# A change to a kernel

A Trainium2 kernel in raw Bass. Each change is traced through the code before it is run; then its result is given, and at the end why.

## The inputs

From the reference program:

~~~python
kernel_name = 'mk_adj_preln_d4_adj_r2_37c2c0'
~~~

The reference program's inputs, by name, type and shape:

~~~text
x: float32 [4096, 128]
adj: float32 [4096, 4096]
L0_gnn_W: float32 [128, 128]
L0_gnn_b: float32 [128]
L1_gnn_inlayer2: float32 [4096, 256]
L1_gnn_W1: float32 [128, 256]
L1_gnn_w2: float32 [128]
L1_gnn_b2: float32 []
L1_gnn_w3: float32 [128]
L1_gnn_b3: float32 []
L2_gnn_weight: float32 [128, 128]
L3_gnn_embed: float32 [128, 128]
L3_gnn_layer: float32 [256, 128]
L3_gnn_embed_bias: float32 [128]
L3_gnn_layer_bias: float32 [128]
~~~

## The kernel

This version passes the check below. Parts that the changes do not touch are left out, as marked.

~~~python
import itertools
from contextlib import ExitStack
import concourse.bass as bass
from concourse import mybir
F32 = mybir.dt.float32
F32R = mybir.dt.float32r
BF16 = mybir.dt.bfloat16
ALU = mybir.AluOpType
ACT = mybir.ActivationFunctionType
AX = mybir.AxisListType
P = 128
N = 4096
F = 128
TILES = N // P
R4 = 4
ROWS = R4 * P
BLOCKS = N // ROWS
QUARTERS = 4
QCOLS = N // QUARTERS
QT = QCOLS // P
HALF = N // 2
LAG = 3
BUFS = 4
STEPS = BLOCKS * TILES
TAKE_SUMS, STAGE, WEIGH = 3, 4, 5
TURN_H, EMBED_H, TAKE_PQ2, LOGS2, DOT2, TANH2, MOBIUS2, LOGS2B, LATE2 = 18, 20, 22, 21, 24, 28, 33, 39, 44
TAKE_PQ3, TANH3, W3, LOGS3, TANH3B, MOBIUS3 = 6, 11, 22, 15, 33, 39
LN_EPS = 1e-5
DEG_EPS = 1e-8
H_EPS = 1e-7
MAX_TANH = 1.0 - 1e-6
MASKED = -1e9
SLOPE = 0.01
SPARES = 12
ORDER0 = [0] + list(range(BLOCKS - 1, 0, -1))
RUNS = [(b, 0, R4 * b) for b in range(1, BLOCKS)] + [(b, R4 * b, TILES) for b in ORDER0]
BELOW = BLOCKS - 1
RUN_START = [sum(j2 - j1 for _, j1, j2 in RUNS[:r]) for r in range(len(RUNS) + 1)]
UNITS0 = [(b, c) for b in ORDER0 for c in range(R4 * b // QT, QUARTERS)]
L0_USES = len(UNITS0) // QUARTERS
POST0_STEPS = 11
POST0 = []
for _o in range(BLOCKS):
    POST0.append(max(RUN_START[BELOW + _o + 1] - RUN_START[BELOW] + LAG + 4, POST0[-1] + POST0_STEPS if POST0 else 0))
GROUPS = TILES // R4
ESTEPS = TILES * GROUPS
def build(nc, x_d, adj_d, w0_d, b0_d, in2_d, w1_d, w2_d, b2_d, w3_d, b3_d, wg2_d, emb_d, lay_d, eb_d, lb_d, out_d):
    ctx = ExitStack()
    with ctx:
        def sb(name, shape, dt=F32):
            return ctx.enter_context(nc.sbuf_tensor(name, shape, dt))
        def sem(name):
            return ctx.enter_context(nc.semaphore(name))
        X = sb("X", [P, TILES, F])
        H = sb("H", [P, TILES, F])
        YA = [sb("YA_hi", [P, TILES, F], F32R), sb("YA_lo", [P, TILES, F], F32R)]
        ring = sb("ring", [P, 4, N])
        quarter = [ring[:, c, :].rearrange("p (r m) -> p r m", r=R4) for c in range(QUARTERS)]
        xw = sb("xw", [P, R4, F])
        yw = sb("yw", [P, R4, F])
        hw = sb("hw", [P, R4, F])
        early = ExitStack()
        e_over = early.enter_context(nc.sbuf_tensor("e_over", [P, N], F32))
        early.close()
        early = ExitStack()
        ones = early.enter_context(nc.sbuf_tensor("ones", [P, P], F32))
        w2B = early.enter_context(nc.sbuf_tensor("w2B", [P, P], F32))
        u2B = early.enter_context(nc.sbuf_tensor("u2B", [P, 2 * F], F32))
        W1 = early.enter_context(nc.sbuf_tensor("W1", [P, 2 * F], F32))
        u3B = early.enter_context(nc.sbuf_tensor("u3B", [P, 2, P], F32))
        early.close()
        hv = sb("hv", [P, R4, F])
        tw = sb("tw", [P, R4, F])
        hT = tw[:, :, :].rearrange("p r n -> p (r n)")
        stage_hi = sb("stage_hi", [P, R4, F], F32R)
        stage_lo = sb("stage_lo", [P, R4, F], F32R)
        oT = [sb(f"oT{e}", [P, ROWS]) for e in range(2)]
        pq = sb("pq", [P, R4, 2 * F])
        sink = sb("sink", [P, R4, F], BF16)
        sink2 = sb("sink2", [P, R4, F], BF16)
        idf = sb("idf", [P, P])
        idr = sb("idr", [P, P], F32R)
        W0 = sb("W0", [P, F])
        W2 = sb("W2", [P, F])
        EL = sb("EL", [P, 2 * F])
        IL = sb("IL", [P, 2 * F])
        w23 = sb("w23", [P, 2])
        u23 = sb("u23", [P, 2, 2])
        b0B = sb("b0B", [P, F])
        eB = sb("eB", [P, F])
        lB = sb("lB", [P, F])
        b23 = sb("b23", [P, 2])
        y2 = sb("y2", [P, 2])
        nhalf = sb("nhalf", [P, TILES])
        half = sb("half", [P, R4])
# ... lines 96 to 102 left out
        nh2 = sb("nh2", [P, TILES])
        dpart = sb("dpart", [P, QUARTERS, R4])
        st = sb("st", [P, R4, 6])
        mv = sb("mv", [P, R4, 2])
# ... lines 107 to 130 left out
        in2T = early.enter_context(nc.sbuf_tensor("in2T", [P, 2, 2, ROWS], F32))
        products1 = early.enter_context(nc.sbuf_tensor("products1", [P, TILES // 2, 2 * F], BF16))
        early.close()
        early = ExitStack()
        ET = early.enter_context(nc.sbuf_tensor("ET", [P, BUFS, R4, P], F32))
        R = early.enter_context(nc.sbuf_tensor("R", [P, HALF], F32))
# ... lines 137 to 140 left out
        f2B = early.enter_context(nc.sbuf_tensor("f2B", [P, N], F32))
        e_beside = early.enter_context(nc.sbuf_tensor("e_beside", [P, N], F32))
        early.close()
        unwanted = e_beside[:, :].bitcast(BF16)
        LG = [e_beside[:, :], ring[:, 2, :], ring[:, 3, :], e_over[:, :]]
        YB = [sb("YB_hi", [P, TILES, F], F32R), sb("YB_lo", [P, TILES, F], F32R)]
        FEATURES = [YA, YA, YB]
        in2 = [H[:, :, :].rearrange("p (t k) f -> p t (k f)", k=2),
               e_beside[:, :].rearrange("p (t m) -> p t m", m=2 * F)]
        TP = [ctx.enter_context(nc.psum_tensor(f"TP{i}", [P, ROWS], F32)) for i in range(BUFS)]
        OT = [ctx.enter_context(nc.psum_tensor(f"OT{i}", [P, ROWS], F32)) for i in range(2)]
        PP = ctx.enter_context(nc.psum_tensor("PP", [P, 2, ROWS], F32))
        PQ = PP[:, :, :].rearrange("p a (r n) -> p (a r) n", n=2 * F)
        sums_in = sem("sums_in")
        consts_in = sem("consts_in")
        x_in = sem("x_in")
        in2_in = [sem(f"in2_in{i}") for i in range(4)]
# ... lines 158 to 172 left out
        f_copied = sem("f_copied")
        summed = sem("summed")
        summed_act = sem("summed_act")
        part_kept = sem("part_kept")
        deg_ready = sem("deg_ready")
# ... lines 178 to 189 left out
        yhi_ready = sem("yhi_ready")
# ... lines 191 to 215 left out
        hT_turned = sem("hT_turned")
        hT_ready = sem("hT_ready")
# ... lines 218 to 239 left out
        il_ready = sem("il_ready")
        x_final = sem("x_final")
        stored = sem("stored")
        block = ctx.enter_context(nc.Block())
        ROWTILE_USES = BLOCKS + L0_USES
        QUARTER_USES = [None,
                        [ROWTILE_USES + TILES // 2] * 2 + [ROWTILE_USES] * 2,
                        [ROWTILE_USES + BLOCKS + TILES // 2] * 2 + [ROWTILE_USES + BLOCKS] * 2]
        SUMS_DMAS, CONST_DMAS = 5, 8
        PER2 = 63
        PER3 = 47
        def tiles_of(t, s):
            return t[:, bass.ds(s * R4, R4), :]
        def cols_of(t, s):
            return t[:, bass.ds(s * R4, R4)]
        def per_row(t):
            return t.rearrange("p (r o) -> p r o", o=1).to_broadcast([P, R4, F])
        def per_col(t):
            return t.rearrange("p (o n) -> p o n", o=1).to_broadcast([P, R4, F])
        def spare_column(e):
            return (spare[:, e, i:i + 1] for i in itertools.cycle(range(SPARES)))
        def part_of(b):
            return H[:, b * R4:(b + 1) * R4, :].rearrange("p r n -> p (r n)")
        def run_of_block(s):
            return s - 1
        def column_blocks_below(s, c):
            return min(max(R4 * s - QT * c, 0), QT)
        def settle(carrier, s, value):
            eng, carry = carrier
            eng.wait_ge(s, value)
            if not isinstance(value, int):
                carry()
        def blocks_loop(eng, body):
            body(0, True)
            with eng.Fori(1, BLOCKS // 2) as q:
                body(q, False)
        @block.sync
        def _(sp):
            def load(s, c):
                sp.dma_start(quarter[c], adj_d[bass.ds(s * ROWS, ROWS), c * QCOLS:(c + 1) * QCOLS]
                             .rearrange("(r p) m -> p r m", p=P)).then_inc(adj_in[c], 16)
            def load_pass(base, after):
                for c in range(QUARTERS):
                    after(c)
                    load(0, c)
                with sp.Fori(1, BLOCKS) as s:
                    for c in range(QUARTERS):
                        sp.wait_ge(turned, s * TILES + (base - TILES + QT * (c + 1)))
                        load(s, c)
            def quarter_used(s, c):
                if s == 0:
                    sp.wait_ge(summed, c + 1)
                elif c % 2 == 0:
                    sp.wait_ge(summed, QUARTERS + (s - 1) * 2 + c // 2 + 1)
                else:
                    sp.wait_ge(summed_act, (s - 1) * 2 + c // 2 + 1)
                if column_blocks_below(s, c):
                    sp.wait_ge(turned, RUN_START[run_of_block(s)] + QT * c + column_blocks_below(s, c))
            for i in range(4):
                sp.dma_start(in2[i // 2][:, (i % 2) * 2 * R4:(i % 2 + 1) * 2 * R4, :],
                             in2_d[i * 2 * ROWS:(i + 1) * 2 * ROWS, :].rearrange("(t p) m -> p t m", p=P))\
                    .then_inc(in2_in[i], 16)
            for c in range(QUARTERS):
                load(0, c)
                if c == 1:
                    sp.dma_start(X[:, :, :], x_d.rearrange("(t p) f -> p t f", p=P)).then_inc(x_in, 16)
            for s in range(1, BLOCKS):
                for c in range(QUARTERS):
                    quarter_used(s - 1, c)
                    load(s, c)
            unit_end = [RUN_START[BELOW + ORDER0.index(b)] + QT * (c + 1) - R4 * b for b, c in UNITS0]
            for n, (b, c) in enumerate(UNITS0):
                slot = n % QUARTERS
                if n < QUARTERS:
                    quarter_used(BLOCKS - 1, slot)
                else:
                    sp.wait_ge(turned, unit_end[n - QUARTERS])
                first = max(b * ROWS - c * QCOLS, 0)
                sp.dma_start(quarter[slot][:, :, first:QCOLS],
                             adj_d[b * ROWS:(b + 1) * ROWS, c * QCOLS + first:(c + 1) * QCOLS]
                             .rearrange("(r p) m -> p r m", p=P)).then_inc(adj_in[slot], 16)
            for e in range(2):
                sp.wait_ge(turned, unit_end[len(UNITS0) - QUARTERS + e])
                sp.dma_start(ring[:, e, :], adj_d[e * P:(e + 1) * P, :]).then_inc(adj_in[e], 16)
            with sp.Fori(1, TILES // 2) as u:
                for e in range(2):
                    sp.wait_ge(multiplied, u * 4 + (2 * e - 2))
                    sp.dma_start(ring[:, e, :], adj_d[bass.ds(u * (2 * P) + e * P, P), :]).then_inc(adj_in[e], 16)
            def after_layer1(c):
                if c < 2:
                    sp.wait_ge(multiplied, 2 * (TILES - 2 + c + 1))
                else:
                    sp.wait_ge(et_turned, ESTEPS - GROUPS * (4 - c))
            load_pass(STEPS, after_layer1)
            load_pass(2 * STEPS, lambda c: sp.wait_ge(turned, 2 * STEPS - TILES + QT * (c + 1)))
            out_v = out_d.rearrange("(t p) f -> p t f", p=P)
            for s in range(BLOCKS):
                sp.wait_ge(x_final, s + 1)
                sp.dma_start(out_v[:, s * R4:(s + 1) * R4, :], X[:, s * R4:(s + 1) * R4, :]).then_inc(stored, 16)
            sp.wait_ge(stored, 16 * BLOCKS)
        @block.tensor
        def _(pe):
# ... lines 342 to 366 left out
            def turn(p, s, j):
                c = j // QT
                if j % QT == 0:
                    pe.wait_ge(adj_in[c], s * 16 + 16 * (QUARTER_USES[p][c] + 1))
                for r in range(R4):
                    mm = pe.transpose(TP[j % BUFS][:, r * P:(r + 1) * P],
                                      quarter[c][:, r, (j % QT) * P:(j % QT + 1) * P], idf[:, :])
                mm.then_inc(turned, 1)
            def product(p, s, e, j, first_block):
# ... lines 376 to 394 left out
            def weigh(p, s, e):
# ... lines 396 to 401 left out
                else:
                    if not (p == 1 and isinstance(s, int) and s == 0):
                        pe.wait_ge(pq_ready, s + (p - 1) * BLOCKS)
                for r in range(R4):
# ... lines 406 to 411 left out
            def turn_h(s):
                pe.wait_ge(hw_ready, s + 1)
                for r in range(R4):
                    mm = pe.transpose(PP[:, 1, r * P:(r + 1) * P], hw[:, r, :], idf[:, :])
                mm.then_inc(hT_turned, 1)
            def embed_h(s):
                pe.wait_ge(hT_ready, s + 1)
                for r in range(R4):
                    mm = pe.matmul(PQ[:, r, :], hT[:, r * P:(r + 1) * P], EL[:, :], start=True, stop=True)
                mm.then_inc(pq_done, 1)
            def stages(p, block_of, j):
                s, e = block_of
                if j == WEIGH:
                    weigh(p, s, e)
                if p == 1 and j == TURN_H:
                    turn_h(s)
                if p == 1 and j == EMBED_H:
                    embed_h(s)
            def gcn_pass(p):
                def body(q, first):
                    for k in range(2 * TILES):
                        e, j = divmod(k, TILES)
                        turn(p, q * 2 + e, j)
                        if k >= LAG:
                            e2, j2 = divmod(k - LAG, TILES)
                            product(p, q * 2 + e2, e2, j2, first and e2 == 0)
                        elif not first:
                            product(p, q * 2 - 1, 1, TILES + k - LAG, False)
                        elif p == 2:
                            product(1, BLOCKS - 1, 1, TILES + k - LAG, False)
                        if first and e == 0:
# ... lines 443 to 451 left out
            def turn0(k, r, j):
# ... lines 453 to 456 left out
                else:
                    slot, uses = UNITS0.index((b, c)) % QUARTERS, BLOCKS + UNITS0.index((b, c)) // QUARTERS
                if j % QT == 0 or j == j1:
                    pe.wait_ge(adj_in[slot], 16 * (uses + 1))
                for i in range(R4):
                    mm = pe.transpose(TP[k % BUFS][:, i * P:(i + 1) * P],
                                      quarter[slot][:, i, (j % QT) * P:(j % QT + 1) * P], idf[:, :])
                mm.then_inc(turned, 1)
            def product0(k, r, j):
                b, j1, j2 = RUNS[r]
                if j == j1:
                    if r < 2:
                        pe.wait_ge(f_copied, BLOCKS)
                    elif r < BELOW + 2:
                        pe.wait_ge(part_kept, r - 1)
                    else:
# ... lines 473 to 486 left out
            pe.wait_ge(ident_r, 1)
            pe.wait_ge(consts_in, 16 * CONST_DMAS)
            steps = [(r, j) for r, (_, j1, j2) in enumerate(RUNS) for j in range(j1, j2)]
            for k, (r, j) in enumerate(steps):
# ... lines 491 to 493 left out
                if k - RUN_START[BELOW] + 2 in POST0:
                    o = POST0.index(k - RUN_START[BELOW] + 2)
                    weigh(0, o, o % 2)
            for k in range(STEPS - LAG, STEPS):
                product0(k, *steps[k])
            weigh(0, BLOCKS - 1, (BLOCKS - 1) % 2)
            def turn_e(t, i, g):
                if g % (GROUPS // 2) == 0:
                    pe.wait_ge(exp_done, t * 2 + (g // (GROUPS // 2) + 1))
                for k in range(R4):
                    mm = pe.transpose(TP[g % BUFS][:, k * P:(k + 1) * P],
                                      LG[i % 4][:, (g * R4 + k) * P:(g * R4 + k + 1) * P], idf[:, :])
                mm.then_inc(et_turned, 1)
# ... lines 507 to 517 left out
                    mm = pe.matmul(OT[i // R4][:, r * P:(r + 1) * P], ET[:, g % BUFS, k, :], H[:, g * R4 + k, :],
                                   start=(g == 0 and k == 0), stop=(g == GROUPS - 1 and k == R4 - 1))
                mm.then_inc(et_used, 1)
            def attend(q, first):
                for i in range(2 * R4):
                    for g in range(GROUPS):
                        turn_e(q * 8 + i, i, g)
                        i2, g2 = (i, g - 2) if g >= 2 else (i - 1, g + GROUPS - 2)
                        if i2 >= 0:
                            product_e(q * 8 + i2, q * 2 + i2 // R4, i2, g2, first and i2 == 0, first)
                        elif not first:
                            product_e(q * 8 - 1, q * 2 - 1, 7, g2, False, False)
            blocks_loop(pe, attend)
            for g in range(GROUPS - 2, GROUPS):
                product_e(TILES - 1, BLOCKS - 1, 7, g, False, False)
            gcn_pass(1)
            gcn_pass(2)
        @block.scalar
        def _(act):
            act_spare = spare_column(0)
            act_carry = (act, lambda: act.activation(next(act_spare), nhalf[:, 0:1], ACT.Copy))
            column, row = (lambda d: d.rearrange("(n a) -> n a", a=1)), (lambda d: d.rearrange("(a n) -> a n", a=1))
            for dst, src in ((W1, w1_d), (w23[:, 0:1], column(w2_d)), (w23[:, 1:2], column(w3_d)),
                             (b23[:, 0:1], row(b2_d).to_broadcast([P, 1])),
                             (b23[:, 1:2], row(b3_d).to_broadcast([P, 1]))):
                act.dma_start(dst[:, :], src).then_inc(sums_in, 16)
            for dst, src in ((W0, w0_d), (W2, wg2_d), (EL[:, 0:F], emb_d), (EL[:, F:2 * F], lay_d[0:F, :]),
                             (IL[:, F:2 * F], lay_d[F:2 * F, :]), (b0B, row(b0_d).to_broadcast([P, F])),
                             (eB, row(eb_d).to_broadcast([P, F])), (lB, row(lb_d).to_broadcast([P, F]))):
                act.dma_start(dst[:, :], src).then_inc(consts_in, 16)
            act.wait_ge(ident, 2)
            act.activation(idr[:, :], idf[:, :], ACT.Copy).then_inc(ident_r, 1)
            act.wait_ge(consts, 5)
            act.wait_ge(sums_in, 16 * SUMS_DMAS)
            act.activation(w2B[:, :], ones[:, :], ACT.Copy, scale=w23[:, 0:1]).then_inc(w2_spread, 1)
            act.wait_ge(u_done, 1)
            act.activation(u2B[:, :], PP[:, 0, 0:2 * F], ACT.Copy).then_inc(u2_copied, 1)
            act.activation(u23[:, :, :].rearrange("p a b -> p (a b)"), PP[:, 1, 0:4], ACT.Copy).then_inc(u_copied, 1)
            act.wait_ge(u_copied, 1)
            act.wait_ge(consts, 5)
            act.activation(u3B[:, 0, :], ones[:, :], ACT.Copy, scale=u23[:, 0, 1:2])
            act.activation(u3B[:, 1, :], ones[:, :], ACT.Copy, scale=u23[:, 1, 1:2]).then_inc(u_spread, 1)
            for s in range(BLOCKS):
                e = s % 2
                for k in range(2):
                    act.wait_ge(in2_turned, s * 2 + (k + 1))
                    act.activation(in2T[:, e, k, :], TP[2 * e + k][:, :], ACT.Copy).then_inc(in2_copied, 1)
                act.wait_ge(f_done, s + 1)
                act.activation(f2B[:, s * ROWS:(s + 1) * ROWS], OT[e][:, :], ACT.Identity, bias=b23[:, 1:2])\
                   .then_inc(f_copied, 1)
            act.wait_ge(consts_in, 16 * CONST_DMAS)
            act.activation(sink[:, 0, :], eB[:, :], ACT.Square, accum_out=y2[:, 0:1]).then_inc(y2_done, 1)
            act.wait_ge(y2_done, 1)
            act.activation(sink[:, 1, :], lB[:, :], ACT.Square, accum_out=y2[:, 1:2]).then_inc(y2_done, 1)
            def row_sum(s, c, r):
                if c == 1 and r == 0:
                    act.wait_ge(deg_ready, s)
                if r == 0:
                    act.wait_ge(adj_in[c], 16 * (s + 1))
                n = (c // 2) * R4 + r
                ins = act.activation(unwanted[:, n * QCOLS:(n + 1) * QCOLS], quarter[c][:, r, :], ACT.Copy,
                                     accum_out=dpart[:, c, r:r + 1])
                if r == R4 - 1:
                    ins.then_inc(summed_act, 1)
            def split_hi0(k):
                act.wait_ge(turned, k + 1)
                if k < BUFS:
                    act.wait_ge(f_done, BLOCKS)
                else:
                    act.wait_ge(spent, k - BUFS + 1)
                act.activation(hi[:, k % BUFS, :], TP[k % BUFS][:, :], ACT.Copy).then_inc(hi_done, 1)
            def keep_part(r):
                act.wait_ge(spent, RUN_START[r + 1])
                act.activation(part_of(RUNS[r][0]), OT[r % 2][:, :], ACT.Copy).then_inc(part_kept, 1)
            def bend(t, i, c):
                half_of = slice(c * HALF, (c + 1) * HALF)
                act.activation(LG[i % 4][:, half_of], f2B[:, half_of], ACT.Relu, bias=mf1[:, bass.ds(t, 1)],
                               scale=SLOPE - 1.0).then_inc(bent, 1)
            act.wait_ge(mf1_ready, 1)
            for s in range(1, BLOCKS):
                r = run_of_block(s)
                for c in range(QUARTERS):
                    for i in range(QT):
                        if i < column_blocks_below(s, c):
                            split_hi0(RUN_START[r] + c * QT + i)
                        if r and c * QT + i == LAG:
                            keep_part(r - 1)
                        if c % 2 and i % 2:
                            row_sum(s, c, i // 2)
            act.wait_ge(summed_act, 2 * (BLOCKS - 1))
            for c in range(2):
                bend(0, 0, c)
            for k in range(RUN_START[BELOW], STEPS):
                split_hi0(k)
                if k == RUN_START[BELOW] + LAG:
                    keep_part(BELOW - 1)
            def split_hi(p, s, j, first):
                act.wait_ge(turned, s * TILES + (p * STEPS + j + 1))
                if first and j < BUFS and p == 1:
                    act.wait_ge(et_used, ESTEPS)
                else:
                    act.wait_ge(spent, s * TILES + (p * STEPS + j - BUFS + 1))
                act.activation(hi[:, j % BUFS, :], TP[j % BUFS][:, :], ACT.Copy).then_inc(hi_done, 1)
            def take_sums(p, s, e):
                act.wait_ge(spent, s * TILES + (p * STEPS + TILES))
                act.activation(oT[e][:, :], OT[e][:, :], ACT.Copy).then_inc(oT_ready, 1)
            def squares(src, dst, ready, part=None):
                for r in range(R4) if part is None else (2 * part, 2 * part + 1):
                    ins = act.activation(sink[:, r, :], src[:, r, 0:F], ACT.Square, accum_out=dst[:, r:r + 1])
                if part != 0:
                    ins.then_inc(ready, 1)
            def take_hT(s):
                act.wait_ge(hT_turned, s + 1)
                act.activation(hT, PP[:, 1, :], ACT.Copy).then_inc(hT_ready, 1)
            def take_pq(p, s):
                if p == 1:
                    act.wait_ge(pq_done, s + 1)
                else:
                    act.wait_ge(post_done, s + (2 * BLOCKS + 1))
                if not (p == 1 and isinstance(s, int) and s == 0):
                    act.wait_ge(pq_used, s + (p - 1) * BLOCKS)
                    if p == 1:
                        act.wait_ge(q_kept, s)
                    else:
                        act.wait_ge(q_kept, BLOCKS)
                act.activation(pq[:, :, :], PQ[:, :, :], ACT.Copy).then_inc(pq_ready, 1)
            def logs(n):
                act.wait_ge(nrm_ready, n)
                act.activation(ln1[:, :], nrc[:, :], ACT.Ln, bias=1.0)
                act.activation(ln2[:, :], nrc[:, :], ACT.Ln, bias=1.0, scale=-1.0).then_inc(ln_ready, 1)
            def tanh(n):
                act.wait_ge(nth_ready, n)
                act.activation(th[:, :], nth[:, :], ACT.Tanh).then_inc(th_ready, 1)
            L2_LOGS, L2_TANHS = 2 * BLOCKS, BLOCKS
            def post2(s, j):
                if j == TURN_H - 1:
                    act.wait_ge(hw_ready, s + 1)
                    squares(hw, sq1, sq1_ready, 0)
                if j == TURN_H:
                    squares(hw, sq1, sq1_ready, 1)
                if j == TURN_H + 1:
                    take_hT(s)
                if j == TAKE_PQ2:
                    take_pq(1, s)
                if j == TAKE_PQ2 + 1:
                    act.wait_ge(pq_ready, s + 1)
                    squares(pq, sq2, sq2_ready, 0)
                if j == TAKE_PQ2 + 2:
                    squares(pq, sq2, sq2_ready, 1)
                if j == LOGS2:
                    logs(s * 2 + 1)
                if j == TANH2:
                    tanh(s + 1)
                if j == MOBIUS2 + 3:
                    act.wait_ge(mixed, s + 1)
                    squares(hv, sq3, sq3_ready, 0)
                if j == MOBIUS2 + 4:
                    squares(hv, sq3, sq3_ready, 1)
                if j == LOGS2B:
                    logs(s * 2 + 2)
            def post3(s, j):
# ... lines 679 to 696 left out
            def gcn_pass(p):
                def stages(p, s, e, j):
                    if j == TAKE_SUMS:
                        take_sums(p, s, e)
                    (None, post2, post3)[p](s, j)
                def body(q, first):
                    for k in range(2 * TILES):
                        e, j = divmod(k, TILES)
                        split_hi(p, q * 2 + e, j, first and e == 0)
                        if not first:
                            stages(p, q * 2 + (e - 2), e, TILES + j)
                        if not (first and e == 0):
# ... lines 709 to 721 left out
            def exps(t, i, c):
                lg = LG[i % 4][:, c * HALF:(c + 1) * HALF]
                act.wait_ge(m_ready, t + 1)
                act.activation(lg, lg, ACT.Exp, bias=negm[:, i % 4:i % 4 + 1],
                               accum_out=rsum[:, i // R4, c, i % R4:i % R4 + 1]).then_inc(exp_done, 1)
            def take_e(t, g, first_tile):
                act.wait_ge(et_turned, t * GROUPS + (g + 1))
                if first_tile and g < BUFS:
                    act.wait_ge(spent, STEPS)
                else:
                    act.wait_ge(et_used, t * GROUPS + (g - BUFS + 1))
                act.activation(ET[:, g % BUFS, :, :].rearrange("p k m -> p (k m)"), TP[g % BUFS][:, :], ACT.Copy)\
                   .then_inc(et_copied, 1)
            def beside(t, i, first_tile, parts):
                for g in range(GROUPS):
                    if g % 2 == 0:
                        parts[g // 2]()
                    take_e(t, g, first_tile)
# ... lines 740 to 742 left out
                    def bend_part(c):
                        if not first:
                            settle(act_carry, et_turned, t * GROUPS + ((c + 1) * (GROUPS // 2) - 4 * GROUPS))
                        elif i == 3:
                            act.wait_ge(post_done, BLOCKS)
                        elif i > 3:
                            act.wait_ge(et_turned, (i - 4) * GROUPS + (c + 1) * (GROUPS // 2))
                        elif i:
                            act.wait_ge(turned, STEPS)
                        bend(t, i, c)
# ... lines 753 to 774 left out
        def _(dve):
            dve_spare = spare_column(1)
            dve_carry = (dve, lambda: dve.memset(next(dve_spare), 0.0))
            def ln_sums(prep, s, part):
                if part == 0:
                    dve.wait_ge(x_new, s + (prep * BLOCKS + 1))
                for r in (2 * part, 2 * part + 1):
                    ins = dve.bn_stats(st[:, r, :], xw[:, r, :])
                if part:
                    ins.then_inc(bn_stat, 1)
            def ln_variance(prep, s):
                n = s + (prep * BLOCKS + 1)
                settle(dve_carry, bn_stat, n)
                for r in range(R4):
                    ins = dve.bn_aggr(mv[:, r, :], st[:, r, :])
                ins.then_inc(bn_agg, 1)
                dve.wait_ge(bn_agg, n)
                dve.tensor_scalar(ve[:, :], mv[:, :, 1], LN_EPS, None, ALU.add).then_inc(var_ready, 1)
            def ln_scale(prep, s, part):
                if part == 0:
                    dve.wait_ge(rstd_ready, s + (prep * BLOCKS + 1))
                for r in (2 * part, 2 * part + 1):
                    ins = dve.tensor_scalar(yw[:, r, :], xw[:, r, :], mv[:, r, 0:1], rs[:, r:r + 1],
                                            ALU.subtract, ALU.mult)
                if part:
                    ins.then_inc(normed, 1)
            def ln_relu(prep, s, b):
                dve.wait_ge(normed, s + (prep * BLOCKS + 1))
                if prep == 1:
                    dve.tensor_scalar(tiles_of(H, b), yw[:, :, :], 0.0, None, ALU.max).then_inc(h_ready, 1)
                elif prep == 3:
                    dve.tensor_scalar(hw[:, :, :], yw[:, :, :], 0.0, None, ALU.max).then_inc(hw_ready, 1)
                else:
                    dve.tensor_scalar(tiles_of(YA[0], s), yw[:, :, :], 0.0, None, ALU.max).then_inc(yhi_ready, 1)
            def ln_lo(prep, s):
                dve.wait_ge(yhi_ready, s + (prep // 2 * BLOCKS + 1))
                dve.scalar_tensor_tensor(out=tiles_of(YA[1], s), in0=yw[:, :, :], scalar=0.0,
                                         in1=tiles_of(YA[0], s).bitcast(F32), op0=ALU.max, op1=ALU.subtract)\
                   .then_inc(y_ready, 1)
            def keep_x(prep, s):
                dve.tensor_scalar(tiles_of(X, s), xw[:, :, :], 1.0, None, ALU.mult).then_inc(x_kept, 1)
            def stage(p, s):
                dve.wait_ge(spent, s * TILES + p * STEPS)
                dve.tensor_scalar(stage_hi[:, :, :], tiles_of(YA[0], s).bitcast(F32), 1.0, None, ALU.mult)
                dve.tensor_scalar(stage_lo[:, :, :], tiles_of(YA[1], s).bitcast(F32), 1.0, None, ALU.mult)\
                   .then_inc(staged, 1)
            dve.wait_ge(u2_copied, 1)
            for t in range(TILES):
                if t % (2 * R4) == 0:
                    dve.wait_ge(in2_in[t // (2 * R4)], 16)
                if t == TILES // 2:
                    dve.wait_ge(f1_summed, 1)
                ins = dve.tensor_tensor_reduce(products1[:, t % (TILES // 2), :], in2[t // 16][:, t % 16, :], u2B[:, :], 1.0, 0.0,
                                               ALU.mult, ALU.add, f1[:, t:t + 1])
                if t % (TILES // 2) == TILES // 2 - 1:
                    ins.then_inc(f1_summed, 1)
            dve.wait_ge(f1_summed, 2)
            dve.wait_ge(sums_in, 16 * SUMS_DMAS)
# ... lines 833 to 836 left out
            def row_sum(s, c, r):
                if c == 0 and r == 0 and s:
                    dve.wait_ge(deg_ready, s)
                if r == 0:
                    dve.wait_ge(adj_in[c], 16 * (s + 1))
                ins = dve.tensor_reduce(dpart[:, c, r:r + 1], quarter[c][:, r, :], AX.X, ALU.add)
                if r == R4 - 1:
                    ins.then_inc(summed, 1)
            def split_lo0(k):
                dve.wait_ge(hi_done, k + 1)
                dve.tensor_tensor(lo[:, k % BUFS, :], TP[k % BUFS][:, :], hi[:, k % BUFS, :].bitcast(F32),
                                  ALU.subtract).then_inc(lo_done, 1)
            def features0(s, j):
                if j < 2:
                    ln_scale(0, s, j)
                if j == 2:
                    ln_relu(0, s, s)
                if j == 3:
                    ln_lo(0, s)
            def norm0(s, j):
                if j == 0:
                    if s:
                        dve.wait_ge(y_ready, s)
                    dve.tensor_copy(xw[:, :, :], tiles_of(X, s)).then_inc(x_new, 1)
                if j in (1, 2):
                    ln_sums(0, s, j - 1)
                if j == 3:
                    ln_variance(0, s)
            for s in range(BLOCKS):
                for c in range(QUARTERS):
                    for i in range(QT):
                        if i < column_blocks_below(s, c):
                            split_lo0(RUN_START[run_of_block(s)] + c * QT + i)
                        if i % 2 and (c % 2 == 0 or s == 0):
                            row_sum(s, c, i // 2)
                        if i % 2 and c == 1 and s:
                            features0(s - 1, i // 2)
                        if i % 2 and c == 3:
                            norm0(s, i // 2)
                if s:
                    dve.wait_ge(summed_act, 2 * s)
                dve.wait_ge(summed, QUARTERS + 2 * s)
                dve.tensor_reduce(deg[:, s * R4:(s + 1) * R4], dpart[:, :, :].rearrange("p c r -> p r c"), AX.X,
                                  ALU.add).then_inc(deg_ready, 1)
            dve.wait_ge(consts_in, 16 * CONST_DMAS)
            def split_lo(p, s, j):
                dve.wait_ge(hi_done, s * TILES + (p * STEPS + j + 1))
                dve.tensor_tensor(lo[:, j % BUFS, :], TP[j % BUFS][:, :], hi[:, j % BUFS, :].bitcast(F32),
                                  ALU.subtract).then_inc(lo_done, 1)
            def xw_free(prep, s):
                if not (prep == 1 and isinstance(s, int) and s == 0):
                    dve.wait_ge(x_kept, s + (prep - 1) * BLOCKS)
            def take_sums0(o):
                r, b = BELOW + o, ORDER0[o]
                dve.wait_ge(spent, RUN_START[r + 1])
                if b:
                    dve.wait_ge(part_kept, b)
                    ins = dve.tensor_tensor(oT[o % 2][:, :], OT[r % 2][:, :], part_of(b), ALU.add)
                else:
                    ins = dve.tensor_scalar(oT[o % 2][:, :], OT[r % 2][:, :], 1.0, None, ALU.mult)
                ins.then_inc(oT_ready, 1)
            def post0(o, j):
                b = ORDER0[o]
                if j == 0:
# ... lines 901 to 903 left out
                    else:
                        dve.wait_ge(h_ready, o)
                    dve.tensor_tensor(yw[:, :, :], PP[:, 0, :].rearrange("p (r n) -> p r n", r=R4),
                                      per_row(cols_of(d0, b)), ALU.mult).then_inc(scaled, 1)
                if j == 1:
                    dve.wait_ge(scaled, o + 1)
                    dve.tensor_tensor(yw[:, :, :], yw[:, :, :], per_col(b0B[:, :]), ALU.add).then_inc(biased0, 1)
                if j == 2:
                    dve.wait_ge(biased0, o + 1)
                    xw_free(1, o)
                    dve.scalar_tensor_tensor(out=xw[:, :, :], in0=yw[:, :, :], scalar=0.0, in1=tiles_of(X, b),
                                             op0=ALU.max, op1=ALU.add).then_inc(x_new, 1)
                norm_steps(1, o, j - 3, b)
# ... lines 917 to 929 left out
            def post2(s, j):
                if j == WEIGH + 2:
                    dve.wait_ge(post_done, s + (BLOCKS + 1))
                    dve.scalar_tensor_tensor(out=yw[:, :, :], in0=PP[:, 0, :].rearrange("p (r n) -> p r n", r=R4),
                                             scalar=0.0, in1=per_row(cols_of(d2, s)), op0=ALU.max, op1=ALU.mult)\
                       .then_inc(scaled, 1)
                if j == WEIGH + 3:
                    dve.wait_ge(scaled, s + (BLOCKS + 1))
                    xw_free(3, s)
                    dve.tensor_tensor(xw[:, :, :], yw[:, :, :], tiles_of(X, s), ALU.add).then_inc(x_new, 1)
                norm_steps(3, s, j - (WEIGH + 4))
                if j in (DOT2, DOT2 + 1):
                    bias_dot(pq, eB, pq_ready, s + 1, j - DOT2)
                if j == DOT2 + 2:
                    dve.wait_ge(sq1_ready, s + 1)
                    dve.tensor_scalar(tiles_of(H, s), pq[:, :, F:2 * F], 1.0, None, ALU.mult).then_inc(q_kept, 1)
                    dve.tensor_scalar(cols_of(nh2, s), sq1[:, :], 1.0, None, ALU.mult).then_inc(nh2_kept, 1)
                mobius(pq[:, :, 0:F], eB, s, s + 1, pq_used, j - MOBIUS2)
                late2(s, j - LATE2)
            def bias_dot(src, bias, ready, n, part):
                if part == 0:
                    dve.wait_ge(ready, n)
                for r in (2 * part, 2 * part + 1):
                    ins = dve.tensor_tensor_reduce(sink2[:, r, :], src[:, r, 0:F], bias[:, :], 1.0, 0.0, ALU.mult,
                                                   ALU.add, dot[:, r:r + 1])
                if part:
                    ins.then_inc(dot_ready, 1)
            def mobius(src, bias, s, n, used, j):
                dst = hv if used is not None else yw
                if j == 0:
                    dve.wait_ge(mix_ready, n)
                    dve.tensor_tensor(dst[:, :, :], src, per_row(al[:, :]), ALU.mult)\
                       .then_inc(used if used is not None else w_scaled, 1)
                if j == 1:
                    dve.tensor_tensor(tw[:, :, :], per_col(bias[:, :]), per_row(be[:, :]), ALU.mult)\
                       .then_inc(bias_scaled, 1)
                if j == 2:
                    dve.wait_ge(bias_scaled, n)
                    dve.tensor_tensor(dst[:, :, :], dst[:, :, :], tw[:, :, :], ALU.add).then_inc(mixed, 1)
            def late2(s, j):
                if j == 0:
                    dve.wait_ge(s_ready, s + 1)
                    dve.tensor_tensor(tw[:, :, :], hv[:, :, :], per_row(sc1[:, :]), ALU.mult).then_inc(y3_scaled, 1)
                if j == 1:
                    dve.wait_ge(y3_scaled, s + 1)
                    dve.tensor_scalar(tiles_of(YB[0], s), tw[:, :, :], 1.0, None, ALU.mult).then_inc(yhi_ready, 1)
                if j == 2:
                    dve.wait_ge(yhi_ready, s + (2 * BLOCKS + 1))
                    dve.tensor_tensor(tiles_of(YB[1], s), tw[:, :, :], tiles_of(YB[0], s).bitcast(F32),
                                      ALU.subtract).then_inc(y_ready, 1)
            def post3(s, j):
# ... lines 981 to 986 left out
                if j == W3 + 2:
                    dve.wait_ge(pq_used, s + (BLOCKS + 1))
                    dve.tensor_tensor(hv[:, :, :], hv[:, :, :], tw[:, :, :], ALU.add).then_inc(w_ready, 1)
                if j in (W3 + 4, W3 + 5):
                    bias_dot(hv, lB, w_ready, s + 1, j - (W3 + 4))
                mobius(hv[:, :, :], lB, s, s + (BLOCKS + 1), None, j - MOBIUS3)
                if j == MOBIUS3 + 3:
                    dve.wait_ge(mixed, s + (BLOCKS + 1))
                    dve.tensor_tensor(tiles_of(X, s), yw[:, :, :], tiles_of(X, s), ALU.add).then_inc(x_final, 1)
            def gcn_pass(p):
                post = (None, post2, post3)[p]
# ... lines 998 to 1056 left out
            def take_attention(s, e, j):
# ... lines 1058 to 1065 left out
                if j == 1:
                    dve.wait_ge(l1_taken, s + 1)
                    xw_free(2, s)
                    dve.tensor_tensor(xw[:, :, :], yw[:, :, :], tiles_of(X, s), ALU.add).then_inc(x_new, 1)
                norm_steps(2, s, j - 2)
            def attend(q, first):
# ... lines 1072 to 1087 left out
        def _(pool):
            pool_spare = spare_column(2)
            def idle():
                return pool.tensor_tensor(next(pool_spare), half[:, 0:1], half[:, 0:1], ALU.add)
# ... lines 1092 to 1102 left out
            pool.wait_ge(consts, 5)
            pool.tensor_copy(IL[:, 0:F], idf[:, :]).then_inc(il_ready, 1)
            def root(prep, s):
                n = s + (prep * BLOCKS + 1)
                pool.wait_ge(var_ready, n)
                if prep != 2:
                    pool.tensor_tensor(rs[:, :], ve[:, :], nhalf[:, 0:R4], ALU.pow).then_inc(rstd_ready, 1)
                else:
                    pool.tensor_tensor(ps[:, 0, :], ve[:, :], nhalf[:, 0:R4], ALU.pow).then_inc(pow_done, 1)
                    settle(pool_carry, pow_done, s + 1)
                    pool.tensor_tensor(rs[:, :], ps[:, 0, :], cols_of(d2, s), ALU.mult).then_inc(rstd_ready, 1)
# ... lines 1114 to 1128 left out
            def add_f2(t, i):
                for c in range(2):
                    half_of = slice(c * HALF, (c + 1) * HALF)
                    pool.wait_ge(bent, t * 2 + (c + 1))
                    pool.tensor_tensor(LG[i % 4][:, half_of], LG[i % 4][:, half_of], f2B[:, half_of], ALU.add)\
                        .then_inc(bent_added, 1)
# ... lines 1135 to 1145 left out
            class Chain:
                def __init__(self, base):
                    self.base, self.n = base, 0
                def then(self, ins):
                    ins.then_inc(pool_step, 1)
                    self.n += 1
                    pool.wait_ge(pool_step, self.base + self.n)
                def tt(self, out, a, b, op):
                    self.then(pool.tensor_tensor(out, a, b, op))
                def ts(self, out, a, s1, s2, op0, op1=ALU.bypass):
                    idle()
                    self.then(pool.tensor_scalar(out, a, s1, s2, op0, op1) if s2 is not None
                              else pool.tensor_scalar(out, a, s1, None, op0))
            def bounded_norm(ch, out, square, scale=None):
                ch.tt(out, square, half[:, :], ALU.pow)
                if scale is not None:
                    ch.tt(out, out, scale, ALU.mult)
                ch.ts(out, out, H_EPS, None, ALU.max)
# ... lines 1164 to 1211 left out
            def post2(s):
                root(3, s)
                settle(pool_carry, sq1_ready, s + 1)
                ch = Chain(s * PER2)
                bounded_norm(ch, nrm[:, :], sq1[:, :])
                log_map(ch, sc0[:, :], s * 2 + 1)
                mix(ch, sq2[:, :], y2[:, 0:1], sc0[:, :], s + 1, s + 1, s + 1)
                settle(pool_carry, sq3_ready, s + 1)
                bounded_norm(ch, nrm[:, :], sq3[:, :])
                log_map(ch, sc1[:, :], s * 2 + 2)
                idle().then_inc(s_ready, 1)
                assert ch.n == PER2, ch.n
# ... lines 1224 to 1247 left out
_INS = ['x', 'adj', 'L0_gnn_W', 'L0_gnn_b', 'L1_gnn_inlayer2', 'L1_gnn_W1', 'L1_gnn_w2', 'L1_gnn_b2', 'L1_gnn_w3',
        'L1_gnn_b3', 'L2_gnn_weight', 'L3_gnn_embed', 'L3_gnn_layer', 'L3_gnn_embed_bias', 'L3_gnn_layer_bias']
def kernel(**inputs):
# ... lines 1251 to 1256 left out
    for name in _INS:
# ... lines 1258 to 1261 left out
        args.append(nc.dram_tensor(f"in_{name}_dram", a.shape, _mybir.dt.from_np(a.dtype), kind="ExternalInput").ap())
    out = nc.dram_tensor("out_0_dram", (4096, 128), _mybir.dt.float32, kind="ExternalOutput").ap()
# ... lines 1264 to 1267 left out
~~~

## The check

Each version is built for the chip and then run in the instruction-level simulator with its race detector on. The run must end, and the outputs must be finite and agree with the reference within bounds. A version can fail by a data race, a semaphore race, a deadlock, NaN or inf, wrong values, a read of memory that it has not written, or a refusal by the build. The simulator fills memory that was never written with NaN and refuses most reads of bytes that still belong to an earlier tile.

## Change 1, to the kernel above

~~~diff
--- before.py
+++ after.py
@@ -23,7 +23,7 @@
 BUFS = 4
 STEPS = BLOCKS * TILES
 TAKE_SUMS, STAGE, WEIGH = 3, 4, 5
-TURN_H, EMBED_H, TAKE_PQ2, LOGS2, DOT2, TANH2, MOBIUS2, LOGS2B, LATE2 = 18, 20, 22, 21, 24, 28, 33, 39, 44
+TURN_H, EMBED_H, TAKE_PQ2, LOGS2, DOT2, TANH2, MOBIUS2, LOGS2B, LATE2 = 18, 20, 22, 21, 24, 28, 33, 39, 49
 TAKE_PQ3, TANH3, W3, LOGS3, TANH3B, MOBIUS3 = 6, 11, 22, 15, 33, 39
 LN_EPS = 1e-5
 DEG_EPS = 1e-8
@@ -38,6 +38,7 @@
 RUN_START = [sum(j2 - j1 for _, j1, j2 in RUNS[:r]) for r in range(len(RUNS) + 1)]
 UNITS0 = [(b, c) for b in ORDER0 for c in range(R4 * b // QT, QUARTERS)]
 L0_USES = len(UNITS0) // QUARTERS
+ACT_SUMS_MORE = 8
 POST0_STEPS = 11
 POST0 = []
 for _o in range(BLOCKS):
@@ -71,7 +72,7 @@
         early.close()
         hv = sb("hv", [P, R4, F])
         tw = sb("tw", [P, R4, F])
-        hT = tw[:, :, :].rearrange("p r n -> p (r n)")
+        hT = yw[:, :, :].rearrange("p r n -> p (r n)")
         stage_hi = sb("stage_hi", [P, R4, F], F32R)
         stage_lo = sb("stage_lo", [P, R4, F], F32R)
         oT = [sb(f"oT{e}", [P, ROWS]) for e in range(2)]
@@ -258,8 +259,16 @@
             return t.rearrange("p (o n) -> p o n", o=1).to_broadcast([P, R4, F])
         def spare_column(e):
             return (spare[:, e, i:i + 1] for i in itertools.cycle(range(SPARES)))
+        def column(d):
+            return d.rearrange("(n a) -> n a", a=1)
+        def row(d):
+            return d.rearrange("(a n) -> a n", a=1)
         def part_of(b):
             return H[:, b * R4:(b + 1) * R4, :].rearrange("p r n -> p (r n)")
+        def on_act(s, c):
+            return s > 0 and (c % 2 == 1 or (c == 2 and s >= ACT_SUMS_MORE))
+        ACT_QUARTERS = [(s, c) for s in range(BLOCKS) for c in range(QUARTERS) if on_act(s, c)]
+        DVE_QUARTERS = [(s, c) for s in range(BLOCKS) for c in range(QUARTERS) if not on_act(s, c)]
         def run_of_block(s):
             return s - 1
         def column_blocks_below(s, c):
@@ -287,12 +296,10 @@
                         sp.wait_ge(turned, s * TILES + (base - TILES + QT * (c + 1)))
                         load(s, c)
             def quarter_used(s, c):
-                if s == 0:
-                    sp.wait_ge(summed, c + 1)
-                elif c % 2 == 0:
-                    sp.wait_ge(summed, QUARTERS + (s - 1) * 2 + c // 2 + 1)
+                if on_act(s, c):
+                    sp.wait_ge(summed_act, ACT_QUARTERS.index((s, c)) + 1)
                 else:
-                    sp.wait_ge(summed_act, (s - 1) * 2 + c // 2 + 1)
+                    sp.wait_ge(summed, DVE_QUARTERS.index((s, c)) + 1)
                 if column_blocks_below(s, c):
                     sp.wait_ge(turned, RUN_START[run_of_block(s)] + QT * c + column_blocks_below(s, c))
             for i in range(4):
@@ -303,6 +310,10 @@
                 load(0, c)
                 if c == 1:
                     sp.dma_start(X[:, :, :], x_d.rearrange("(t p) f -> p t f", p=P)).then_inc(x_in, 16)
+            for dst, src in ((W0, w0_d), (W2, wg2_d), (EL[:, 0:F], emb_d), (EL[:, F:2 * F], lay_d[0:F, :]),
+                             (IL[:, F:2 * F], lay_d[F:2 * F, :]), (b0B, row(b0_d).to_broadcast([P, F])),
+                             (eB, row(eb_d).to_broadcast([P, F])), (lB, row(lb_d).to_broadcast([P, F]))):
+                sp.dma_start(dst[:, :], src).then_inc(consts_in, 16)
             for s in range(1, BLOCKS):
                 for c in range(QUARTERS):
                     quarter_used(s - 1, c)
@@ -536,15 +547,10 @@
         def _(act):
             act_spare = spare_column(0)
             act_carry = (act, lambda: act.activation(next(act_spare), nhalf[:, 0:1], ACT.Copy))
-            column, row = (lambda d: d.rearrange("(n a) -> n a", a=1)), (lambda d: d.rearrange("(a n) -> a n", a=1))
             for dst, src in ((W1, w1_d), (w23[:, 0:1], column(w2_d)), (w23[:, 1:2], column(w3_d)),
                              (b23[:, 0:1], row(b2_d).to_broadcast([P, 1])),
                              (b23[:, 1:2], row(b3_d).to_broadcast([P, 1]))):
                 act.dma_start(dst[:, :], src).then_inc(sums_in, 16)
-            for dst, src in ((W0, w0_d), (W2, wg2_d), (EL[:, 0:F], emb_d), (EL[:, F:2 * F], lay_d[0:F, :]),
-                             (IL[:, F:2 * F], lay_d[F:2 * F, :]), (b0B, row(b0_d).to_broadcast([P, F])),
-                             (eB, row(eb_d).to_broadcast([P, F])), (lB, row(lb_d).to_broadcast([P, F]))):
-                act.dma_start(dst[:, :], src).then_inc(consts_in, 16)
             act.wait_ge(ident, 2)
             act.activation(idr[:, :], idf[:, :], ACT.Copy).then_inc(ident_r, 1)
             act.wait_ge(consts, 5)
@@ -570,12 +576,15 @@
             act.wait_ge(y2_done, 1)
             act.activation(sink[:, 1, :], lB[:, :], ACT.Square, accum_out=y2[:, 1:2]).then_inc(y2_done, 1)
             def row_sum(s, c, r):
+                n = ACT_QUARTERS.index((s, c))
+                if n > 1 and r == 0:
+                    act.wait_ge(summed_act, n - 1)
                 if c == 1 and r == 0:
                     act.wait_ge(deg_ready, s)
                 if r == 0:
                     act.wait_ge(adj_in[c], 16 * (s + 1))
-                n = (c // 2) * R4 + r
-                ins = act.activation(unwanted[:, n * QCOLS:(n + 1) * QCOLS], quarter[c][:, r, :], ACT.Copy,
+                region = n % 2 * R4 + r
+                ins = act.activation(unwanted[:, region * QCOLS:(region + 1) * QCOLS], quarter[c][:, r, :], ACT.Copy,
                                      accum_out=dpart[:, c, r:r + 1])
                 if r == R4 - 1:
                     ins.then_inc(summed_act, 1)
@@ -602,9 +611,9 @@
                             split_hi0(RUN_START[r] + c * QT + i)
                         if r and c * QT + i == LAG:
                             keep_part(r - 1)
-                        if c % 2 and i % 2:
+                        if on_act(s, c) and i % 2:
                             row_sum(s, c, i // 2)
-            act.wait_ge(summed_act, 2 * (BLOCKS - 1))
+            act.wait_ge(summed_act, len(ACT_QUARTERS))
             for c in range(2):
                 bend(0, 0, c)
             for k in range(RUN_START[BELOW], STEPS):
@@ -867,15 +876,15 @@
                     for i in range(QT):
                         if i < column_blocks_below(s, c):
                             split_lo0(RUN_START[run_of_block(s)] + c * QT + i)
-                        if i % 2 and (c % 2 == 0 or s == 0):
+                        if i % 2 and not on_act(s, c):
                             row_sum(s, c, i // 2)
                         if i % 2 and c == 1 and s:
                             features0(s - 1, i // 2)
                         if i % 2 and c == 3:
                             norm0(s, i // 2)
                 if s:
-                    dve.wait_ge(summed_act, 2 * s)
-                dve.wait_ge(summed, QUARTERS + 2 * s)
+                    dve.wait_ge(summed_act, sum(b <= s for b, _ in ACT_QUARTERS))
+                dve.wait_ge(summed, sum(b <= s for b, _ in DVE_QUARTERS))
                 dve.tensor_reduce(deg[:, s * R4:(s + 1) * R4], dpart[:, :, :].rearrange("p c r -> p r c"), AX.X,
                                   ALU.add).then_inc(deg_ready, 1)
             dve.wait_ge(consts_in, 16 * CONST_DMAS)
~~~

### Trace

1. Diff, in order.
   - `LATE2` goes 44 → 49: steps of `late2` (tw, hv, sc1, YB; `s_ready`, `y3_scaled`, `yhi_ready`, `y_ready`).
   - `ACT_SUMS_MORE = 8` is new.
   - `hT` becomes a view of `yw` instead of `tw`.
   - `column`, `row`, `on_act`, `ACT_QUARTERS`, `DVE_QUARTERS` are defined in `build`.
   - `quarter_used` takes its values on `summed` and `summed_act` from the lists.
   - Eight constant loads (`consts_in`) move from the scalar queue to the sync queue, after the first adjacency loads and X.
   - The scalar `row_sum` gets a self-wait on `summed_act` and a `region` index into `unwanted`.
   - The guards of both `row_sum` calls and the three totals before `bend` and `deg` are rewritten.

2. Lists. `BLOCKS = 4096 // 512 = 8`, so `s >= ACT_SUMS_MORE` is never true for s in 0..7, and `on_act` is `s > 0 and c % 2 == 1`. ACT_QUARTERS is (1,1),(1,3),(2,1),…,(7,3): 14 entries, with index (s−1)·2 + c//2. DVE_QUARTERS is (0,0..3),(1,0),(1,2),…,(7,2): 18 entries, with index 4 + (s−1)·2 + c//2 for s > 0.

3. `quarter_used` by hand. (0,2): `summed >= 3`, as before. (3,2): old 4 + 4 + 1 + 1 = 10; new index 9, plus 1 = 10. (7,3): old 12 + 1 + 1 = 14; new index 13, plus 1 = 14. The `turned` wait below is untouched, so buffer reuse in `ring` stays ordered.

4. Totals. For s = 1, `sum(b <= s …)` gives 2 on ACT_QUARTERS and 6 on DVE_QUARTERS, against `2 * s = 2` and `QUARTERS + 2 * s = 6`. For s = 7 they give 14 and 18. For s = 0, 0 and 4, the first guarded by `if s`. The wait before `bend(0, 0, c)` is 14 both ways. The vector guard `not on_act(s, c)` equals `c % 2 == 0 or s == 0`. No quarter is summed twice or left out.

5. Self-wait in the scalar `row_sum`. Could `act.wait_ge(summed_act, n - 1)` wait for something not yet issued? For n = 2, i.e. (2,1), it needs 1, which (1,1) gives; n = 13 needs 12, given by entries 0..11. All are earlier on the same engine and depend on nothing after the wait. `region = n % 2 * R4 + r`: n % 2 equals c//2 here, so regions are 0..7 as before; the last ends at 8·1024 BF16 elements, the size of the bitcast `e_beside`. Reuse two quarters later is covered by the wait itself. No hang and no overrun.

6. Constants on the sync queue. Nothing before them waits: four `in2` loads, four `load(0, c)`, and X carry no `wait_ge`. Hence the scalar engine's `wait_ge(consts_in, 16 * CONST_DMAS)` cannot be in a cycle with `quarter_used`. Eight transfers of 16 give 128, and the printed waits ask for exactly 128. The Trainium skill on DMA says that only the full count shows all data landed, and that a shared count below it proves nothing about one transfer. The printed waits use the full total.

7. Destinations: W0, W2, EL, IL[:, F:2F], b0B, eB, lB. Are they under an early tensor? `e_over` spans 16384 bytes from `hv`: hv 2048, tw 2048, stage 2·2048, oT 2·2048, pq 4096, total 16384, ending at `idf`. The small early group is 512 + 512 + 1024 + 1024 + 1024 = 4096 bytes, i.e. hv and tw. The constants lie past both. The pool writes IL[:, 0:F], disjoint columns. `row` and `column` are defined in `build` before the sync body, and the scalar body finds them as closures.

8. `hT` in `yw`: write side. The scalar engine writes it in `take_hT(s)` at j = 19, after `act.wait_ge(hT_turned, s + 1)`. PE raises that after `pe.wait_ge(hw_ready, s + 1)`, which the vector engine raises on `ln_relu(3, s)`, the reader of `yw`. Does the vector engine touch `yw` after that for this block? In `post2`, `yw` is written at j = 7, read at j = 8, and used by the norm of prep 3. `mobius` gets `pq_used`, so `dst = hv`. `norm_steps` is left out; the printed `ln_lo` writes YA and counts `y_ready` with `prep // 2`, so it belongs to preps 0 and 2.

9. `hT` in `yw`: read side. `embed_h(s)` waits `hT_ready >= s + 1` and reads `hT`. The next write of `yw` is `post2(s+1, 7)`, after `dve.wait_ge(post_done, s + 10)`. The body of `weigh` is partly left out, but its place is printed: WEIGH = 5 of block s+1 follows EMBED_H = 20 of block s on PE. The Trainium skill on TensorE says matmuls complete in program order, so that `post_done` implies the reads of `hT(s)` are done; the scalar write precedes them through `hT_ready`. First trip: s = 0 writes hT, then block 1's scaled product waits `post_done >= 10`. Last trip: s = 7, then `post3` reuses `yw` only in a later `mobius`, past pass-2 products and `weigh`. Ordered both ways.

10. Before the first trip: attention's `yw` uses are on the vector engine, ahead of `ln_relu(3, 0)`, and the Trainium skill on PSUM gives that queue as strict FIFO. `hw_ready` thus stands after them. `yw` is outside `e_over`, so attention logits do not overlap it either.

11. `LATE2 = 49`. Steps 49, 50, 51 of block s coincide with 17, 18, 19 of block s+1. With the old `hT` in `tw`, 51 would meet `take_hT(s+1)`; `hT` is now elsewhere. `tw` is next written by `mobius` of s+1 at 34, i.e. 66 of s, on the same vector queue. `hv` is next written at 33, i.e. 65 of s. Neither precedes the reads at 49..51.

12. `sc1` held five steps longer. May the pool overwrite it for s+1 first? Its second `log_map` follows `settle(pool_carry, sq3_ready, s + 2)`, whose squares wait on `mixed`, raised by `mobius(s+1)` at 35, after `late2(s)` on the vector engine. The read is over; `late2` at step 50 even waits `y3_scaled` for it.

13. Could the later wait on `s_ready` hang? The pool raises it after `logs(2s + 2)` at scalar step 39 and `mixed` at 35, both ahead of 49. The vector norm of s+1 at 41..48 waits on pool `root(3, s+1)`, which stands after `s_ready` of s. No pool step for s waits on `late2(s)`.

14. Last block. Steps 32..63 of block 7 fall beside pass 2, as `elif p == 2: product(1, BLOCKS - 1, 1, …)` indicates; the vector engine's tail code is left out. At steps 17..19 YB of block 7 would be made; PE's product for j = 28 comes at k = 31, so there is slack. YB's early tenants, `f2B` and `e_beside`, have their last uses in attention and are older than before.

15. Forecast: the quarter lists reproduce the old numbers, and the moved loads wait on nothing. The riskiest new access is the scalar write of `hT` into `yw`, closed by `hw_ready` through `hT_turned` before it and `post_done` after its reads. The left-out tail of the vector pass is the remaining doubt. The version is expected to pass.

Verdict before the run: it passes the check (chance of passing: 90 in 100).

### Result

The version passed the check.

## Why change 1 passed

A near version failed with a data race:

~~~text
RaceCondition: Single-core race (core 0)
WRITE(tw) without proper synchronization with prior op READ(tw) which is DVE instruction #1419, but this WRITE is only synchronized with DVE instructions through #1415.
Prior Instruction I-11845 : DVE TensorScalarPtr out=[dt.float32r@YB_hi_set:R[DVE_tmp_11843][[4096, 128], [1, 512]]] in=[dt.float32@tw_set:[[512, 128], [1, 512]], 1] op0=AluOpType.mult reverse0=False op1=AluOpType.bypass reverse1=False apply_transpose=False is_tensor_scalar_addr=False is_scalar_tensor_tensor=False is_tensor_tensor_scan=False negate_second_output=False  update:S[yhi_ready]++1
[cut]
~~~

From that version to this one:

~~~diff
--- before.py
+++ after.py
@@ -73,5 +73,5 @@
         hv = sb("hv", [P, R4, F])
         tw = sb("tw", [P, R4, F])
-        hT = tw[:, :, :].rearrange("p r n -> p (r n)")
+        hT = yw[:, :, :].rearrange("p r n -> p (r n)")
         stage_hi = sb("stage_hi", [P, R4, F], F32R)
         stage_lo = sb("stage_lo", [P, R4, F], F32R)
~~~

The version holds because `hT` left `tw` when `late2` moved later. With `LATE2` at 49, `late2(s)` runs at steps 49 to 51, beside steps 17 to 19 of block s+1. `take_hT(s+1)` comes at `TURN_H + 1`, step 19. It waits only for `hT_turned`, which PE raises after `hw_ready`; the vector engine raises `hw_ready` in `ln_relu(3, s+1)`, ahead of those `late2` instructions.

The near version kept `hT = tw[...]`. Its message names I-11845, `late2`'s copy of `tw` into `YB_hi` with `update:S[yhi_ready]`, DVE #1419. The write to `tw` was ordered only through #1415, likely the `ln_relu` that raises `hw_ready`; the cut text does not name the writer, but the one line that differs moves only `hT`, and `take_hT` is the only printed writer through `hT`. With `LATE2` at 44, `late2` stood at steps 12 to 14 of block s+1; that version passed, so it was covered there, likely by `hw_ready`, though the step of `ln_relu(3, s+1)` stands in the left-out `norm_steps`.

In `yw` the same wait suffices: `ln_relu(3, s)` is the last printed reader of `yw` before `hT` is written. The next writer, `post2(s+1)` at step 7, waits for `post_done`, whose `weigh` follows `embed_h(s)` on PE. The rule comes from the message and code: a semaphore orders only what the incrementing engine issued, or had waited for, up to that increment.

The trace in hindsight. The forecast was right. Steps 8 and 9 decided it, with step 11 giving the reason for the move: it saw that with `hT` in `tw` "51 would meet `take_hT(s+1)`". The message shows the same conflict with the read one step earlier, at 50. At least three details are wrong, none of which changes the verdict. Step 7 ends `e_over` at `idf`; `sink` and `sink2` stand between `pq` and `idf`, so it ends at `sink`. Step 8 says that `ln_lo` counts `y_ready` with `prep // 2`; that term is in its wait on `yhi_ready`. Step 14 counts slack as if steps 49 to 51 of block 7 fell at k = 17 to 19 of pass 2; PE issues block 7's last products of pass 1 at k = 0 to 2 of pass 2 and `take_sums` at step 3 waits for them, so step 3 already falls there, and the printed lines do not show that slack.

Recounted: 14 and 18 entries; 10 and 14 for (3,2) and (7,3); regions ending at 8192 BF16 elements; `post_done >= 10` for block 1; 34 + 32 = 66.

Steps 8, 9, 12, 13 and 14 lean on left-out lines: `norm_steps`, part of `weigh` and of `post3`, `log_map`, and the tail of the vector pass. The pass settles those doubts for the simulator; it settles nothing for the chip.

To carry over. When a software-pipelined stage is shifted later, list the buffers it still reads and check each against the next block's writers on other engines. It is enough that those writers wait for an increment on the shifted read or on a later compute instruction of the reading engine, or that the writer uses another buffer whose own accesses are ordered, as here.
